# Same-engine ordering and paired scheduling of the attention, layer-norm and denominator steps in a hand-synchronised pre-LN graph-attention kernel

A Trainium2 kernel in raw Bass, reviewed for correctness before it was run.

## The reference

~~~python
import numpy as np
import jax
import jax.numpy as jnp
def _softmax(x, axis=-1):
    return jax.nn.softmax(x, axis=axis)
def _gelu(x):
    return jax.nn.gelu(x, approximate=True)
def _silu(x):
    return jax.nn.silu(x)
def _sigmoid(x):
    return jax.nn.sigmoid(x)
def _layernorm(x, axis=-1, eps=1e-5):
    m = jnp.mean(x, axis=axis, keepdims=True)
    v = jnp.var(x, axis=axis, keepdims=True)
    return (x - m) / jnp.sqrt(v + eps)
def _scatter_add(tgt, idx, src, axis=0):
    return tgt.at[idx].add(src)
def _segment_sum(src, seg, n):
    return jax.ops.segment_sum(src, seg, n)
kernel_name = 'mk_adj_preln_d1_adj_1024_567e30'
def setup_inputs(seed: int = 0):
    np.random.seed(seed)
    _w = jnp.asarray
    def _rec_inputs():
        import jax
        import jax.numpy as jnp
        _gk = jax.random.key(seed)
        x = -0.0003929 + 0.9999 * jax.random.normal(jax.random.fold_in(_gk, 1), (32, 512, 1024), jnp.float32)
        _a = jax.random.bernoulli(jax.random.fold_in(_gk, 2), 0.0625, (512, 512))
        _a = jnp.logical_or(_a, jnp.swapaxes(_a, -1, -2))
        _a = jnp.logical_or(_a, jnp.eye(512, dtype=bool))
        _af = _a.astype(jnp.float32)
        _af = _af * jax.random.uniform(jax.random.fold_in(_gk, 3), (512, 512), jnp.float32, 0.05, 0.198159)
        adj = _af
        return x, adj
    x, adj = _rec_inputs()
    def _L0_gnn_setup():
        import jax, jax.numpy as jnp
        import numpy as np
        NEG_SLOPE = 0.01
        key = jax.random.key(seed)
        k1, k2, k3, k4, k5 = jax.random.split(key, 5)
        B, C, N, O = (32, 512, 1024, 512)
        x = jax.random.normal(k1, (B, C, N), dtype=jnp.float32)
        wq = jax.random.normal(k2, (C,), dtype=jnp.float32) * (1.0 / np.sqrt(C))
        wk = jax.random.normal(k3, (C,), dtype=jnp.float32) * (1.0 / np.sqrt(C))
        wm = jax.random.normal(k4, (O, C), dtype=jnp.float32) * (1.0 / np.sqrt(C))
        bm = jax.random.normal(k5, (O,), dtype=jnp.float32) * 0.01
        return {'x': x, 'wq': wq, 'wk': wk, 'wm': wm, 'bm': bm}
    _L0_gnn_all = _L0_gnn_setup()
    _L0_gnn_in = {k: v for k, v in _L0_gnn_all.items() if k in ('wq', 'wk', 'bm', )}
    del _L0_gnn_all
    return {
        "x": x,
        "adj": adj,
        "L0_gnn_wq": _L0_gnn_in["wq"],
        "L0_gnn_wk": _L0_gnn_in["wk"],
        "L0_gnn_bm": _L0_gnn_in["bm"],
    }
def reference(x, adj, L0_gnn_wq, L0_gnn_wk, L0_gnn_bm):
    import jax
    import jax.numpy as jnp
    def _L0_gnn_ref(x, wq, wk, wm, bm):
        import jax, jax.numpy as jnp
        import numpy as np
        NEG_SLOPE = 0.01
        q = jnp.einsum('c,bcn->bn', wq, x)
        k = jnp.einsum('c,bcn->bn', wk, x)
        scores = q[:, None, :] + k[:, :, None]
        scores = jnp.where(scores > 0, scores, NEG_SLOPE * scores)
        att = jax.nn.softmax(scores, axis=-1)
        agg = jnp.einsum('bcn,bmn->bcm', x, att)
        out = jnp.einsum('oc,bcm->bom', wm, agg) + bm[None, :, None]
        return jax.nn.relu(out)
    h = jnp.maximum(_layernorm(x, axis=-1), 0.0)
    x = x + _L0_gnn_ref(h, L0_gnn_wq, L0_gnn_wk, adj, L0_gnn_bm)
    return x
_drawn_inputs = setup_inputs
def setup_inputs(seed=0):
    import zlib
    import numpy as np
    out = dict(_drawn_inputs(seed))
    spreads = {}
    factors = {'L0_gnn_wq': 8.0, 'L0_gnn_wk': 8.0, 'L0_gnn_bm': 8.0}
    for name, (base, spread) in spreads.items():
        noise = np.random.default_rng([zlib.crc32(name.encode()), seed]).standard_normal(out[name].shape)
        drawn = base * np.exp(spread * noise) if base else spread * noise
        out[name] = jnp.asarray(drawn.astype(out[name].dtype))
    for name, factor in factors.items():
        out[name] = (out[name] * factor).astype(out[name].dtype)
    return out
~~~

## The kernel before

This version failed with a data race:

~~~text
RaceCondition: Single-core race (core 0)
WRITE(xn) without proper synchronization with prior op READ(xn) which is DVE instruction #38, but this WRITE is only synchronized with DVE instructions through #36.
Prior Instruction I-1422 : DVE TensorScalarPtr wait:S[h_hi_ready]>=1 out=[dt.float16@h_sb_set+4096:[[8192, 128], [1, 1024]]] in=[dt.float32@xn_set:[[2048, 128], [1, 1024]], 0, dt.float16@h_sb_set:[[8192, 128], [1, 1024]]] op0=AluOpType.max reverse0=False op1=AluOpType.subtract reverse1=False apply_transpose=False is_tensor_scalar_addr=False is_scalar_tensor_tensor=True is_tensor_tensor_scan=False negate_second_output=False  update:S[h_ready]++1
Current Instruction I-1423 : DVE TensorScalarPtr out=[dt.float32@xn_set:[[2048, 128], [1, 1024]]] in=[dt.float32@x_sb_set+2048:[[12288, 128], [1, 1024]], dt.float32@mean_var_set+4:[[8, 128], [1, 1]], dt.float32@rstd_set+2:[[4, 128], [1, 1]]] op0=AluOpType.subtract reverse0=False op1=AluOpType.mult reverse1=False apply_transpose=False is_tensor_scalar_addr=False is_scalar_tensor_tensor=False is_tensor_tensor_scan=False negate_second_output=False  update:S[xn_ready]++1
~~~

~~~python
import concourse.bass as bass
from concourse import mybir
from contextlib import ExitStack
def preln_graph_attention_kernel(
    nc: bass.Bass,
    x: bass.AP,
    adj: bass.AP,
    wq: bass.AP,
    wk: bass.AP,
    bm: bass.AP,
    out: bass.AP,
):
    f32, f16, bf16, u32 = mybir.dt.float32, mybir.dt.float16, mybir.dt.bfloat16, mybir.dt.uint32
    ALU = mybir.AluOpType
    ACT = mybir.ActivationFunctionType
    AX = mybir.AxisListType
    NB, C, N = x.shape
    O = adj.shape[0]
    P = 128
    CT, OT, NT = C // P, O // P, N // P
    MH = 512
    HALVES = N // MH
    GROUPS = HALVES * OT
    XS = 3
    OB = 4
    WC = O + 2
    WB = WC // 2
    EPS = 1e-5
    SLOPE = 0.01
    ATT_SCALE = 2.0 ** 15
    Z_CAP = 80.0
    MIN_SCALE = 2.0 ** -120
    EXPONENT_BITS = 0x7F800000
    q_dram = nc.dram_tensor("q_row", [N], f32).ap()
    ab_dram = nc.dram_tensor("ab_rows", [2, N], f32).ap()
    ctx = ExitStack()
    with ctx:
        def sb(name, shape, dt):
            return ctx.enter_context(nc.sbuf_tensor(name, shape, dt))
        def sem(name):
            return ctx.enter_context(nc.semaphore(name))
        x_sb = sb("x_sb", [P, XS, CT, N], f32)
        h_sb = sb("h_sb", [P, 2, CT, N], f16)
        y_sb = sb("y_sb", [P, 2, 2, NT, WC], f16)
        att_sb = sb("att_sb", [P, 2, HALVES, 2, NT, MH], f16)
        w_sb = sb("w_sb", [P, 2, CT, WC], f16)
        rows = sb("rows", [P, 2, N], f32)
        xn = sb("xn", [P, 2, N], f32)
        att_a = sb("att_a", [P, 2, MH], f32)
        att_f = sb("att_f", [P, 2, MH], f32)
        relu_out = sb("relu_out", [P, 2, MH], f32)
        unused = sb("unused", [P, N], bf16)
        stats = sb("stats", [P, CT, 2, 6], f32)
        mean_var = sb("mean_var", [P, CT, 2], f32)
        var_eps = sb("var_eps", [P, CT], f32)
        minus_half = sb("minus_half", [P, CT], f32)
        three_halves = sb("three_halves", [P, CT], f32)
        eps = sb("eps", [P, CT], f32)
        rs0 = sb("rs0", [P, CT], f32)
        rs1 = sb("rs1", [P, CT], f32)
        rs2 = sb("rs2", [P, CT], f32)
        rs3 = sb("rs3", [P, CT], f32)
        rstd = sb("rstd", [P, CT], f32)
        qk_col = sb("qk_col", [P, 2, NT], f32)
        qmax = sb("qmax", [P, 3], f32)
        z_col = sb("z_col", [P, 2, NT], f32)
        r_col = sb("r_col", [P, NT], f32)
        e_col = sb("e_col", [P, 2, NT], f32)
        den = sb("den", [P, NT], f32)
        rden = sb("rden", [P, NT], f32)
        ab_col = sb("ab_col", [P, 2, NT], f32)
        bias = sb("bias", [P, OT], f32)
        out_scale = sb("out_scale", [P, OT], f32)
        qk_scale = sb("qk_scale", [P, 2], f32)
        prep = att_sb[:, :, :, :, :, :].rearrange("p a b c d e -> p (a b c d e)").bitcast(f32)
        adj_f = prep[:, 0:OT * C].rearrange("p (o c) -> p o c", o=OT)
        adj_s = prep[:, OT * C:2 * OT * C].rearrange("p (o c) -> p o c", o=OT)
        qk_all = prep[:, 2 * OT * C:2 * OT * C + 2 * C].rearrange("p (j c) -> p j c", j=2)
        at = 2 * OT * C + 2 * C
        ident = prep[:, at:at + P]
        qk_w = prep[:, at + P:at + P + 2 * CT].rearrange("p (j c) -> p j c", j=2)
        qk_ws = prep[:, at + P + 8:at + P + 8 + 2 * CT].rearrange("p (j c) -> p j c", j=2)
        amax = prep[:, at + P + 16:at + P + 22]
        amax_g = prep[:, at + P + 24:at + P + 30]
        pow2 = prep[:, at + P + 32:at + P + 38]
        inv2 = prep[:, at + P + 40:at + P + 46]
        psY = ctx.enter_context(nc.psum_tensor("psY", [P, 2, 2, 512], f32))
        psO = ctx.enter_context(nc.psum_tensor("psO", [P, OB, MH], f32))
        x_loaded = [[sem(f"x_loaded{o}_{p}") for p in range(2)] for o in range(CT)]
        x_stored = [sem(f"x_stored{o}") for o in range(OT)]
        s_w = sem("weights_loaded")
        s_prep = sem("prep_step")
        s_ident = sem("ident_ready")
        s_const = sem("const_ready")
        s_wT = sem("adj_transposed")
        s_whi = sem("w_hi_ready")
        s_w_ready = sem("w_ready")
        s_stats = sem("stats_ready")
        s_mv = sem("mean_var_ready")
        s_rs = sem("rstd_step")
        s_rstd = sem("rstd_ready")
        s_xn = sem("xn_ready")
        s_hhi = sem("h_hi_ready")
        s_h = sem("h_ready")
        s_ydone = sem("y_done")
        s_yhi = sem("y_hi_ready")
        s_y = sem("y_ready")
        s_qk = sem("qk_ready")
        s_qout = sem("q_in_dram")
        s_qbc = sem("q_spread")
        s_qmax = sem("qmax_step")
        s_z = sem("z_step")
        s_e = sem("e_ready")
        s_den = sem("den_ready")
        s_rden = sem("rden_ready")
        s_ab = sem("ab_ready")
        s_about = sem("ab_in_dram")
        s_abbc = sem("ab_spread")
        s_a = sem("att_a_ready")
        s_af = sem("att_f_ready")
        s_ahi = sem("att_hi_ready")
        s_att = sem("att_ready")
        s_odone = sem("out_done")
        s_relu = sem("out_bank_free")
        s_added = sem("relu_out_free")
        block = ctx.enter_context(nc.Block())
        def slots(eng, slot):
            slot(-1, 1)
            with eng.Fori(0, (NB - 2) // 2) as i:
                for par in range(2):
                    slot(eng.snap(2 * i + par), par)
            slot(NB - 2, 0)
            slot(NB - 1, 1)
        def last(s):
            return NB - 1 - s if isinstance(s, int) else 2
        def x_tile(eng, b, o, lo=0, hi=N):
            if isinstance(b, int):
                return x_sb[:, b % XS, o, lo:hi]
            return x_sb[:, bass.ds(b, 1), o, lo:hi]
        def x_slot(eng, b):
            return b if isinstance(b, int) else eng.snap(b % XS)
        @block.sync
        def _(sp):
            sp.dma_start(adj_f, adj.rearrange("(t p) c -> p t c", p=P)).then_inc(s_w, 16)
            for j, w in enumerate((wq, wk)):
                sp.dma_start(qk_all[:, j, :], w.rearrange("(a c) -> a c", a=1).broadcast_to([P, C])).then_inc(s_w, 16)
            def load_x(b, par, need_store):
                for o in range(CT):
                    if need_store is not None:
                        sp.wait_ge(x_stored[o], need_store)
                    src = x[b, o * P:(o + 1) * P, :] if isinstance(b, int) else \
                        x[bass.ds(b, 1), o * P:(o + 1) * P, :].rearrange("b p n -> p b n")
                    sp.dma_start(x_tile(sp, x_slot(sp, b), o), src).then_inc(x_loaded[o][par], 16)
            load_x(0, 0, None)
            load_x(1, 1, None)
            def slot(s, par):
                if last(s) >= 2 and not (isinstance(s, int) and s < 0):
                    load_x(s + 2, par, s * 16)
                if last(s) >= 1:
                    sp.wait_ge(s_qk, s + 2)
                    sp.dma_start(q_dram.rearrange("(p t) -> p t", t=NT), qk_col[:, 0, :]).then_inc(s_qout, 16)
                    sp.wait_ge(s_qout, (s + 2) * 16)
                    sp.wait_ge(s_att, (s + 1) * 2 * NT)
                    sp.dma_start(rows[:, 0, :], q_dram.rearrange("(a n) -> a n", a=1).broadcast_to([P, N]))\
                      .then_inc(s_qbc, 16)
                    sp.wait_ge(s_ab, s + 2)
                    sp.dma_start(ab_dram.rearrange("j (p t) -> p j t", t=NT), ab_col[:, :, :]).then_inc(s_about, 16)
                    sp.wait_ge(s_about, (s + 2) * 16)
                    sp.dma_start(rows[:, :, :],
                                 ab_dram.rearrange("(a j) n -> a j n", a=1).broadcast_to([P, 2, N]))\
                      .then_inc(s_abbc, 16)
                if not (isinstance(s, int) and s < 0):
                    xs = x_slot(sp, s)
                    for o in range(OT):
                        sp.wait_ge(s_added, s * GROUPS + (2 + GROUPS - OT + o + 1))
                        dst = out[s, o * P:(o + 1) * P, :] if isinstance(s, int) else \
                            out[bass.ds(s, 1), o * P:(o + 1) * P, :].rearrange("b p n -> p b n")
                        sp.dma_start(dst, x_tile(sp, xs, o)).then_inc(x_stored[o], 16)
            slots(sp, slot)
            for o in range(OT):
                sp.wait_ge(x_stored[o], 16 * NB)
        @block.gpsimd
        def _(pool):
            nc.gpsimd.memset(ident, 0.0).then_inc(s_ident, 1)
            nc.gpsimd.memset(minus_half[:, :], -0.5)
            nc.gpsimd.memset(three_halves[:, :], 1.5)
            nc.gpsimd.memset(eps[:, :], EPS).then_inc(s_const, 1)
            nc.gpsimd.memset(relu_out[:, 0, :], 0.0).then_inc(s_added, 1)
            nc.gpsimd.memset(relu_out[:, 1, :], 0.0).then_inc(s_added, 1)
            pool.wait_ge(s_ident, 1)
            nc.gpsimd.affine_select(out=ident, in_=ident, compare_op=ALU.not_equal, fill=1.0, base=0,
                                    pattern=[[-1, P]], channel_multiplier=1).then_inc(s_ident, 1)
            pool.wait_ge(s_const, 1)
            def inverse_root(b):
                pool.wait_ge(s_mv, b + 1)
                nc.gpsimd.tensor_tensor(var_eps[:, :], mean_var[:, :, 1], eps[:, :], ALU.add).then_inc(s_rs, 1)
                pool.wait_ge(s_rs, b * 6 + 1)
                nc.gpsimd.tensor_tensor(rs0[:, :], var_eps[:, :], minus_half[:, :], ALU.pow).then_inc(s_rs, 1)
                pool.wait_ge(s_rs, b * 6 + 2)
                nc.gpsimd.tensor_tensor(rs1[:, :], var_eps[:, :], rs0[:, :], ALU.mult).then_inc(s_rs, 1)
                pool.wait_ge(s_rs, b * 6 + 3)
                nc.gpsimd.tensor_tensor(rs2[:, :], rs1[:, :], rs0[:, :], ALU.mult).then_inc(s_rs, 1)
                pool.wait_ge(s_rs, b * 6 + 4)
                nc.gpsimd.tensor_tensor(rs3[:, :], rs2[:, :], minus_half[:, :], ALU.mult).then_inc(s_rs, 1)
                pool.wait_ge(s_rs, b * 6 + 5)
                nc.gpsimd.tensor_tensor(rs1[:, :], rs3[:, :], three_halves[:, :], ALU.add).then_inc(s_rs, 1)
                pool.wait_ge(s_rs, b * 6 + 6)
                nc.gpsimd.tensor_tensor(rstd[:, :], rs1[:, :], rs0[:, :], ALU.mult).then_inc(s_rstd, 1)
            inverse_root(0)
            def slot(s, par):
                if last(s) >= 2:
                    inverse_root(s + 2)
                if isinstance(s, int) and s < 0:
                    return
                xs = x_slot(pool, s)
                for g in range(GROUPS):
                    half, o = divmod(g, OT)
                    pool.wait_ge(s_relu, s * GROUPS + (CT + g + 1))
                    xt = x_tile(pool, xs, o, half * MH, (half + 1) * MH)
                    nc.gpsimd.tensor_tensor(xt, xt, relu_out[:, g % 2, :], ALU.add).then_inc(s_added, 1)
            slots(pool, slot)
        @block.scalar
        def _(act):
            act.dma_start(bias[:, :], bm.rearrange("(t p) -> p t", p=P), allow_slow_non_contiguous=True).then_inc(s_w, 16)
            for j, w in enumerate((wq, wk)):
                act.dma_start(qk_w[:, j, :], w.rearrange("(t p) -> p t", p=P), allow_slow_non_contiguous=True)\
                   .then_inc(s_w, 16)
            for c in range(CT):
                act.wait_ge(s_wT, c + 1)
                nc.scalar.activation(w_sb[:, 0, c, 0:O], psO[:, c, :], ACT.Copy).then_inc(s_whi, 1)
            def h_hi(b, o):
                act.wait_ge(s_xn, b * CT + (o + 1))
                nc.scalar.activation(h_sb[:, 0, o, :], xn[:, o % 2, :], ACT.Relu).then_inc(s_hhi, 1)
            def exps(b):
                act.wait_ge(s_z, b * 2 + 2)
                nc.scalar.activation(r_col[:, :], z_col[:, 1, :], ACT.Exp)
                nc.scalar.activation(e_col[:, 0, :], qk_col[:, 0, :], ACT.Exp, bias=qmax[:, 1:2])
                nc.scalar.activation(e_col[:, 1, :], qk_col[:, 0, :], ACT.Exp, bias=qmax[:, 2:3], scale=SLOPE)
                nc.scalar.activation(rows[:, 1, :], rows[:, 0, :], ACT.Exp, bias=qmax[:, 2:3], scale=SLOPE)
                nc.scalar.activation(rows[:, 0, :], rows[:, 0, :], ACT.Exp, bias=qmax[:, 1:2]).then_inc(s_e, 1)
            def a_part(b, half, t):
                i = half * NT + t
                if isinstance(b, int) and b == 0 and i < 2:
                    pass
                else:
                    act.wait_ge(s_af, b * 2 * NT + (i - 1))
                if t == 0:
                    act.wait_ge(s_abbc, b * 16 + 16)
                nc.scalar.activation(att_a[:, i % 2, :], rows[:, 0, half * MH:(half + 1) * MH], ACT.Copy,
                                     scale=e_col[:, 0, t:t + 1]).then_inc(s_a, 1)
            def att_hi(b, par, half, t):
                i = half * NT + t
                act.wait_ge(s_af, b * 2 * NT + (i + 1))
                nc.scalar.activation(att_sb[:, par, half, 0, t, :], att_f[:, i % 2, :], ACT.Copy)\
                  .then_inc(s_ahi, 1)
            def y_hi(b, par, t):
                act.wait_ge(s_ydone, b * NT + (t + 1))
                nc.scalar.activation(y_sb[:, par, 0, t, :].rearrange("p (j c) -> p j c", j=2),
                                     psY[:, t % 2, :, 0:WB], ACT.Copy).then_inc(s_yhi, 1)
            def relu(s, g):
                act.wait_ge(s_odone, s * GROUPS + (g + 1))
                act.wait_ge(s_added, s * GROUPS + (g + 1))
                nc.scalar.activation(relu_out[:, g % 2, :], psO[:, g % OB, :], ACT.Relu,
                                     bias=bias[:, g % OT:g % OT + 1],
                                     scale=out_scale[:, g % OT:g % OT + 1]).then_inc(s_relu, 1)
            for o in range(CT):
                h_hi(0, o)
            def slot(s, par):
                first = isinstance(s, int) and s < 0
                for t in range(NT):
                    if not first:
                        a_part(s, 1, t)
                        if t >= 1:
                            att_hi(s, par, 1, t - 1)
                    if last(s) >= 1:
                        y_hi(s + 1, 1 - par, t)
                if not first:
                    att_hi(s, par, 1, NT - 1)
                if last(s) >= 1:
                    exps(s + 1)
                if not first:
                    for g in range(3):
                        relu(s, g)
                if last(s) >= 2:
                    for o in range(CT):
                        h_hi(s + 2, o)
                if not first:
                    for g in range(3, 5):
                        relu(s, g)
                if last(s) >= 1:
                    for t in range(NT):
                        a_part(s + 1, 0, t)
                        if t >= 1:
                            att_hi(s + 1, 1 - par, 0, t - 1)
                        if t == 4 and not first:
                            relu(s, 5)
                    att_hi(s + 1, 1 - par, 0, NT - 1)
                elif not first:
                    relu(s, 5)
                if not first:
                    relu(s, 6)
                    relu(s, 7)
            slots(act, slot)
        @block.vector
        def _(dve):
            dve.wait_ge(s_w, 16 * 6)
            for o in range(OT):
                nc.vector.reduce_max(amax[:, o:o + 1], adj_f[:, o, :], AX.X, apply_absolute_value=True)
            for j in range(2):
                step = nc.vector.reduce_max(amax[:, OT + j:OT + j + 1], qk_all[:, j, :], AX.X,
                                            apply_absolute_value=True)
            step.then_inc(s_prep, 1)
            dve.wait_ge(s_prep, 1)
            nc.vector.tensor_scalar(amax_g, amax, MIN_SCALE, None, ALU.max).then_inc(s_prep, 1)
            dve.wait_ge(s_prep, 2)
            nc.vector.tensor_scalar(pow2.bitcast(u32), amax_g.bitcast(u32), EXPONENT_BITS, None,
                                    ALU.bitwise_and).then_inc(s_prep, 1)
            dve.wait_ge(s_prep, 3)
            nc.vector.reciprocal(inv2, pow2).then_inc(s_prep, 1)
            nc.vector.tensor_scalar(out_scale[:, :], pow2[:, 0:OT], 1.0 / ATT_SCALE, None, ALU.mult)
            nc.vector.tensor_copy(qk_scale[:, :], pow2[:, OT:OT + 2])
            dve.wait_ge(s_prep, 4)
            for o in range(OT):
                nc.vector.tensor_scalar(adj_s[:, o, :], adj_f[:, o, :], inv2[:, o:o + 1], None, ALU.mult)
            for j in range(2):
                step = nc.vector.tensor_scalar(qk_ws[:, j, :], qk_w[:, j, :], inv2[:, OT + j:OT + j + 1], None,
                                               ALU.mult)
            step.then_inc(s_prep, 1)
            dve.wait_ge(s_prep, 5)
            nc.vector.tensor_copy(w_sb[:, 0, :, O:WC].rearrange("p c j -> p j c"), qk_ws).then_inc(s_prep, 1)
            dve.wait_ge(s_prep, 6)
            nc.vector.tensor_tensor(w_sb[:, 1, :, O:WC].rearrange("p c j -> p j c"), qk_ws,
                                    w_sb[:, 0, :, O:WC].rearrange("p c j -> p j c"), ALU.subtract)
            for c in range(CT):
                dve.wait_ge(s_whi, c + 1)
                nc.vector.tensor_tensor(w_sb[:, 1, c, 0:O], psO[:, c, :], w_sb[:, 0, c, 0:O], ALU.subtract)\
                  .then_inc(s_relu, 1)
            def layer_stats(b, par):
                xs = x_slot(dve, b)
                for o in range(CT):
                    dve.wait_ge(x_loaded[o][par], b * 8 + (16 - 8 * par))
                    for j in range(2):
                        step = nc.vector.bn_stats(stats[:, o, j, :],
                                                  x_tile(dve, xs, o, j * 512, (j + 1) * 512))
                step.then_inc(s_stats, 1)
                dve.wait_ge(s_stats, b + 1)
                dve.nop(nofuse=True)
                for o in range(CT):
                    step = nc.vector.bn_aggr(mean_var[:, o, :], stats[:, o, :, :].rearrange("p a b -> p (a b)"))
                step.then_inc(s_mv, 1)
            def layer_norm(b):
                xs = x_slot(dve, b)
                dve.wait_ge(s_rstd, b + 1)
                for o in range(CT + 1):
                    if o < CT:
                        nc.vector.tensor_scalar(xn[:, o % 2, :] if isinstance(b, int) else xn[:, o % 2:o % 2 + 1, :],
                                                x_tile(dve, xs, o), mean_var[:, o, 0:1], rstd[:, o:o + 1],
                                                ALU.subtract, ALU.mult).then_inc(s_xn, 1)
                    if o >= 1:
                        dve.wait_ge(s_hhi, b * CT + o)
                        nc.vector.scalar_tensor_tensor(h_sb[:, 1, o - 1, :], xn[:, (o - 1) % 2, :], 0.0,
                                                       h_sb[:, 0, o - 1, :], ALU.max, ALU.subtract)\
                          .then_inc(s_h, 1)
            def att_sum(b, half, t):
                i = half * NT + t
                if t == 0:
                    dve.wait_ge(s_abbc, b * 16 + 16)
                dve.wait_ge(s_a, b * 2 * NT + (i + 1))
                nc.vector.scalar_tensor_tensor(att_f[:, i % 2, :], rows[:, 1, half * MH:(half + 1) * MH],
                                               e_col[:, 1, t:t + 1], att_a[:, i % 2, :], ALU.mult, ALU.max)\
                  .then_inc(s_af, 1)
            def att_lo(b, par, half, t):
                i = half * NT + t
                dve.wait_ge(s_ahi, b * 2 * NT + (i + 1))
                nc.vector.tensor_tensor(att_sb[:, par, half, 1, t, :], att_f[:, i % 2, :],
                                        att_sb[:, par, half, 0, t, :], ALU.subtract).then_inc(s_att, 1)
            def y_lo(b, par, t):
                dve.wait_ge(s_ydone, b * NT + (t + 1))
                step = nc.vector.tensor_tensor(qk_col[:, :, t], psY[:, t % 2, 1, WB - 2:WB], qk_scale[:, :], ALU.mult)
                if t == NT - 1:
                    step.then_inc(s_qk, 1)
                dve.wait_ge(s_yhi, b * NT + (t + 1))
                nc.vector.tensor_tensor(y_sb[:, par, 1, t, :].rearrange("p (j c) -> p j c", j=2),
                                        psY[:, t % 2, :, 0:WB],
                                        y_sb[:, par, 0, t, :].rearrange("p (j c) -> p j c", j=2),
                                        ALU.subtract).then_inc(s_y, 1)
            def q_max(b):
                dve.wait_ge(s_qbc, b * 16 + 16)
                nc.vector.reduce_max(qmax[:, 0:1], rows[:, 0, :], AX.X).then_inc(s_qmax, 1)
                dve.wait_ge(s_qmax, b + 1)
                nc.vector.tensor_scalar(z_col[:, 0, :], qk_col[:, 1, :], qmax[:, 0:1], 1.0 - SLOPE,
                                        ALU.add, ALU.mult).then_inc(s_z, 1)
                nc.vector.tensor_scalar(qmax[:, 1:2], qmax[:, 0:1], -1.0, None, ALU.mult)
                nc.vector.tensor_scalar(qmax[:, 2:3], qmax[:, 0:1], -SLOPE, None, ALU.mult)
                dve.wait_ge(s_z, b * 2 + 1)
                nc.vector.tensor_scalar(z_col[:, 1, :], z_col[:, 0, :], Z_CAP, None, ALU.min).then_inc(s_z, 1)
            def denominators(b):
                dve.wait_ge(s_e, b + 1)
                for t in range(NT):
                    step = nc.vector.scalar_tensor_tensor(unused[:, :], rows[:, 0, :], r_col[:, t:t + 1],
                                                          rows[:, 1, :], ALU.mult, ALU.max,
                                                          accum_out=den[:, t:t + 1])
                step.then_inc(s_den, 1)
                dve.wait_ge(s_den, b + 1)
                nc.vector.reciprocal(rden[:, :], den[:, :]).then_inc(s_rden, 1)
                dve.wait_ge(s_rden, b + 1)
                nc.vector.tensor_scalar(ab_col[:, 1, :], rden[:, :], ATT_SCALE, None, ALU.mult)
                nc.vector.scalar_tensor_tensor(ab_col[:, 0, :], rden[:, :], ATT_SCALE, r_col[:, :],
                                               ALU.mult, ALU.mult).then_inc(s_ab, 1)
            layer_stats(0, 0)
            layer_norm(0)
            def slot(s, par):
                first = isinstance(s, int) and s < 0
                for t in range(NT):
                    if not first:
                        att_sum(s, 1, t)
                        if t >= 1:
                            att_lo(s, par, 1, t - 1)
                    if last(s) >= 1:
                        y_lo(s + 1, 1 - par, t)
                if not first:
                    att_lo(s, par, 1, NT - 1)
                if last(s) >= 2:
                    layer_stats(s + 2, par)
                if last(s) >= 1:
                    q_max(s + 1)
                    denominators(s + 1)
                if last(s) >= 2:
                    layer_norm(s + 2)
                if last(s) >= 1:
                    for t in range(NT):
                        att_sum(s + 1, 0, t)
                        if t >= 1:
                            att_lo(s + 1, 1 - par, 0, t - 1)
                    att_lo(s + 1, 1 - par, 0, NT - 1)
            slots(dve, slot)
        @block.tensor
        def _(pe):
            pe.wait_ge(s_ident, 2)
            pe.wait_ge(s_prep, 5)
            for c in range(CT):
                for o in range(OT):
                    step = nc.tensor.transpose(psO[:, c, o * P:(o + 1) * P], adj_s[:, o, c * P:(c + 1) * P], ident)
                step.then_inc(s_wT, 1)
            pe.wait_ge(s_relu, CT)
            def y_gemm(b):
                for t in range(NT):
                    if not (isinstance(b, int) and b == 0 and t < 2):
                        pe.wait_ge(s_y, b * NT + (t - 1))
                    for c in range(CT):
                        if t == 0:
                            pe.wait_ge(s_h, b * CT + (c + 1))
                        for n, (hp, wp) in enumerate(((0, 0), (0, 1), (1, 0))):
                            for j in range(2):
                                step = nc.tensor.matmul(psY[:, t % 2, j, 0:WB], h_sb[:, hp, c, t:N:NT],
                                                        w_sb[:, wp, c, j * WB:(j + 1) * WB],
                                                        start=(c == 0 and n == 0), stop=(c == CT - 1 and n == 2))
                    step.then_inc(s_ydone, 1)
            def out_gemm(s, par):
                for g in range(GROUPS):
                    half, o = divmod(g, OT)
                    pe.wait_ge(s_relu, s * GROUPS + (g + 1))
                    for t in range(NT):
                        if g == 0:
                            pe.wait_ge(s_y, s * NT + (t + 1))
                        if o == 0:
                            pe.wait_ge(s_att, s * 2 * NT + (half * NT + t + 1))
                        for n, (yp, ap) in enumerate(((0, 0), (0, 1), (1, 0))):
                            step = nc.tensor.matmul(psO[:, g % OB, :], y_sb[:, par, yp, t, o * P:(o + 1) * P],
                                                    att_sb[:, par, half, ap, t, :],
                                                    start=(t == 0 and n == 0), stop=(t == NT - 1 and n == 2))
                    step.then_inc(s_odone, 1)
            def slot(s, par):
                if last(s) >= 1:
                    y_gemm(s + 1)
                if not (isinstance(s, int) and s < 0):
                    out_gemm(s, par)
            slots(pe, slot)
_INS = ['x', 'adj', 'L0_gnn_wq', 'L0_gnn_wk', 'L0_gnn_bm']
def kernel(**inputs):
    import numpy as _np
    import concourse.bacc as _bacc
    from concourse import mybir as _mybir
    from concourse.bass_utils import run_bass_kernel_spmd as _run
    nc = _bacc.Bacc("TRN2", target_bir_lowering=False, num_devices=1)
    arrays, args = {}, []
    for name in _INS:
        a = _np.ascontiguousarray(inputs[name])
        arrays[f"in_{name}_dram"] = a
        args.append(nc.dram_tensor(f"in_{name}_dram", a.shape, _mybir.dt.from_np(a.dtype), kind="ExternalInput").ap())
    shape = _np.shape(inputs['x'])
    args.append(nc.dram_tensor("out_0_dram", shape, _mybir.dt.float32, kind="ExternalOutput").ap())
    preln_graph_attention_kernel(nc, *args)
    r = _run(nc, [arrays], core_ids=[0])
    return r.results[0]["out_0_dram"]
~~~

## The change

The change orders buffer reuse on the Vector engine with semaphores, after the detector reported a write to `xn` that was not ordered behind the previous read. Layer-norm and attention work is issued in pairs of tiles, so that each two-deep buffer (`xn`, `att_f`) is rewritten only after a wait on `s_h` or `s_att` that covers its last reader. The Scalar engine's program is regrouped in the same pairs so that both engines stay in step. The dummy output `unused` gets two slots, and `s_den` now counts every denominator step instead of one per batch.

~~~diff
--- before.py
+++ after.py
@@ -48,9 +48,9 @@
         xn = sb("xn", [P, 2, N], f32)
         att_a = sb("att_a", [P, 2, MH], f32)
         att_f = sb("att_f", [P, 2, MH], f32)
         relu_out = sb("relu_out", [P, 2, MH], f32)
-        unused = sb("unused", [P, N], bf16)
+        unused = sb("unused", [P, 2, N], bf16)
         stats = sb("stats", [P, CT, 2, 6], f32)
         mean_var = sb("mean_var", [P, CT, 2], f32)
         var_eps = sb("var_eps", [P, CT], f32)
         minus_half = sb("minus_half", [P, CT], f32)
@@ -266,17 +266,19 @@
             for o in range(CT):
                 h_hi(0, o)
             def slot(s, par):
                 first = isinstance(s, int) and s < 0
-                for t in range(NT):
+                for t in range(0, NT, 2):
                     if not first:
                         a_part(s, 1, t)
-                        if t >= 1:
-                            att_hi(s, par, 1, t - 1)
+                        a_part(s, 1, t + 1)
+                        att_hi(s, par, 1, t)
                     if last(s) >= 1:
                         y_hi(s + 1, 1 - par, t)
-                if not first:
-                    att_hi(s, par, 1, NT - 1)
+                    if not first:
+                        att_hi(s, par, 1, t + 1)
+                    if last(s) >= 1:
+                        y_hi(s + 1, 1 - par, t + 1)
                 if last(s) >= 1:
                     exps(s + 1)
                 if not first:
                     for g in range(3):
@@ -287,15 +289,15 @@
                 if not first:
                     for g in range(3, 5):
                         relu(s, g)
                 if last(s) >= 1:
-                    for t in range(NT):
+                    for t in range(0, NT, 2):
                         a_part(s + 1, 0, t)
-                        if t >= 1:
-                            att_hi(s + 1, 1 - par, 0, t - 1)
+                        a_part(s + 1, 0, t + 1)
+                        att_hi(s + 1, 1 - par, 0, t)
+                        att_hi(s + 1, 1 - par, 0, t + 1)
                         if t == 4 and not first:
                             relu(s, 5)
-                    att_hi(s + 1, 1 - par, 0, NT - 1)
                 elif not first:
                     relu(s, 5)
                 if not first:
                     relu(s, 6)
@@ -350,23 +352,27 @@
                 step.then_inc(s_mv, 1)
             def layer_norm(b):
                 xs = x_slot(dve, b)
                 dve.wait_ge(s_rstd, b + 1)
-                for o in range(CT + 1):
-                    if o < CT:
+                for pair in range(0, CT, 2):
+                    for o in (pair, pair + 1):
+                        if not (isinstance(b, int) and b == 0 and o < 2):
+                            dve.wait_ge(s_h, b * CT + (o - 1))
                         nc.vector.tensor_scalar(xn[:, o % 2, :] if isinstance(b, int) else xn[:, o % 2:o % 2 + 1, :],
                                                 x_tile(dve, xs, o), mean_var[:, o, 0:1], rstd[:, o:o + 1],
                                                 ALU.subtract, ALU.mult).then_inc(s_xn, 1)
-                    if o >= 1:
-                        dve.wait_ge(s_hhi, b * CT + o)
-                        nc.vector.scalar_tensor_tensor(h_sb[:, 1, o - 1, :], xn[:, (o - 1) % 2, :], 0.0,
-                                                       h_sb[:, 0, o - 1, :], ALU.max, ALU.subtract)\
+                    for o in (pair, pair + 1):
+                        dve.wait_ge(s_hhi, b * CT + (o + 1))
+                        nc.vector.scalar_tensor_tensor(h_sb[:, 1, o, :], xn[:, o % 2, :], 0.0,
+                                                       h_sb[:, 0, o, :], ALU.max, ALU.subtract)\
                           .then_inc(s_h, 1)
             def att_sum(b, half, t):
                 i = half * NT + t
                 if t == 0:
                     dve.wait_ge(s_abbc, b * 16 + 16)
                 dve.wait_ge(s_a, b * 2 * NT + (i + 1))
+                if not (isinstance(b, int) and b == 0 and i < 2):
+                    dve.wait_ge(s_att, b * 2 * NT + (i - 1))
                 nc.vector.scalar_tensor_tensor(att_f[:, i % 2, :], rows[:, 1, half * MH:(half + 1) * MH],
                                                e_col[:, 1, t:t + 1], att_a[:, i % 2, :], ALU.mult, ALU.max)\
                   .then_inc(s_af, 1)
             def att_lo(b, par, half, t):
@@ -396,13 +402,14 @@
                 nc.vector.tensor_scalar(z_col[:, 1, :], z_col[:, 0, :], Z_CAP, None, ALU.min).then_inc(s_z, 1)
             def denominators(b):
                 dve.wait_ge(s_e, b + 1)
                 for t in range(NT):
-                    step = nc.vector.scalar_tensor_tensor(unused[:, :], rows[:, 0, :], r_col[:, t:t + 1],
-                                                          rows[:, 1, :], ALU.mult, ALU.max,
-                                                          accum_out=den[:, t:t + 1])
-                step.then_inc(s_den, 1)
-                dve.wait_ge(s_den, b + 1)
+                    if not (isinstance(b, int) and b == 0 and t < 2):
+                        dve.wait_ge(s_den, b * NT + (t - 1))
+                    nc.vector.scalar_tensor_tensor(unused[:, t % 2, :], rows[:, 0, :], r_col[:, t:t + 1],
+                                                   rows[:, 1, :], ALU.mult, ALU.max,
+                                                   accum_out=den[:, t:t + 1]).then_inc(s_den, 1)
+                dve.wait_ge(s_den, b * NT + NT)
                 nc.vector.reciprocal(rden[:, :], den[:, :]).then_inc(s_rden, 1)
                 dve.wait_ge(s_rden, b + 1)
                 nc.vector.tensor_scalar(ab_col[:, 1, :], rden[:, :], ATT_SCALE, None, ALU.mult)
                 nc.vector.scalar_tensor_tensor(ab_col[:, 0, :], rden[:, :], ATT_SCALE, r_col[:, :],
@@ -410,30 +417,32 @@
             layer_stats(0, 0)
             layer_norm(0)
             def slot(s, par):
                 first = isinstance(s, int) and s < 0
-                for t in range(NT):
+                for t in range(0, NT, 2):
                     if not first:
                         att_sum(s, 1, t)
-                        if t >= 1:
-                            att_lo(s, par, 1, t - 1)
+                        att_sum(s, 1, t + 1)
+                        att_lo(s, par, 1, t)
                     if last(s) >= 1:
                         y_lo(s + 1, 1 - par, t)
-                if not first:
-                    att_lo(s, par, 1, NT - 1)
+                    if not first:
+                        att_lo(s, par, 1, t + 1)
+                    if last(s) >= 1:
+                        y_lo(s + 1, 1 - par, t + 1)
                 if last(s) >= 2:
                     layer_stats(s + 2, par)
                 if last(s) >= 1:
                     q_max(s + 1)
                     denominators(s + 1)
                 if last(s) >= 2:
                     layer_norm(s + 2)
                 if last(s) >= 1:
-                    for t in range(NT):
+                    for t in range(0, NT, 2):
                         att_sum(s + 1, 0, t)
-                        if t >= 1:
-                            att_lo(s + 1, 1 - par, 0, t - 1)
-                    att_lo(s + 1, 1 - par, 0, NT - 1)
+                        att_sum(s + 1, 0, t + 1)
+                        att_lo(s + 1, 1 - par, 0, t)
+                        att_lo(s + 1, 1 - par, 0, t + 1)
             slots(dve, slot)
         @block.tensor
         def _(pe):
             pe.wait_ge(s_ident, 2)
~~~

## The check

The check is the build for the chip, then a run in the instruction-level simulator with its race detector on. The run must end, and the outputs must be finite and agree with the reference within bounds. The ways it can end:

A. it passes
B. a data race: two accesses to the same memory (SBUF, PSUM or DRAM) that nothing orders, a PSUM bank conflict among them
C. a semaphore race: a wait that different increments can meet, or an increment or clear that is not ordered with a wait and can change what the wait sees
D. deadlock or hang: instructions wait on each other for ever, whether the build finds the cycle, the simulator stops, or the run times out
E. NaN or inf turns up in an output or on the way
F. wrong values: finite, but they differ from the reference by more than the check allows
G. a read of memory that was never written or still holds another tile's data, or an access out of bounds
H. the build refuses the kernel: no space, an operand or instruction that the hardware rules do not allow, or a check of the builder such as low-precision accumulation
I. the chip stops the program with an error

## The review, before the run

The old report fixes the detector's rule. Two adjacent DVE instructions, a read of `xn` and then a write of it, were a race because no semaphore had brought DVE's own progress past #36. Program order on DVE therefore does not count, even for this write-after-read with identical patterns. Every reuse on DVE has to meet that rule.

**Repaired places**
- `xn`: `dve.wait_ge(s_h, b * CT + (o - 1))` covers the subtract at o-2. At o=0 and o=1 of a later batch, 4b-1 and 4b cover o=2 and o=3 of the previous batch. ACT's reads are covered by the `s_hhi` waits. Safe.
- `att_f`: `s_att >= 16b+i-1` means `att_lo(i-2)` is done. That step waited for `att_hi(i-2)`. Safe.
- `att_a`: `s_af >= 16b+i-1` covers `att_sum(i-2)`. Safe.
- `unused`: `s_den >= 8b+t-1` covers step t-2. The reciprocal waits for 8b+8, matching eight increments per batch. `den` is protected through `s_rden`.

**Deadlock**
- Each pair runs on ACT as a(t), a(t+1), hi(t), hi(t+1). On DVE it runs as sum(t), sum(t+1), lo(t), lo(t+1). Every self-wait names an earlier instruction.
- In `y_gemm`, PE needs `s_y` from t-2 only, and `y_lo` keeps its order.
- `relu(s, 5)` after t=4 needs group 5 and the add of group 3, both reachable. No cycle found.

**Other buffers**
- `stats`, `mean_var`, `rstd`, `rden`, `ab_col`, `qmax` and `z_col` are closed through `s_rstd`, `s_mv`, `s_stats`, `s_e` or `s_abbc`.
- `h_sb`, `y_sb` and `att_sb` are released by `s_ydone` or `s_odone` before being rewritten.
- The x slots are released by `x_stored`. `s_relu` starts with four DVE increments, and the waits allow for them.
- SBUF comes to about 206,000 bytes per partition, below the roughly 208 KiB the Trainium skill's SBUF page gives. PSUM uses all eight banks.
- The numerics are unchanged: 2^15 scaling keeps attention within fp16, and the cap of 80 keeps `den` finite.

**Least trusted: `exps` on ACT, which the change does not touch.** Its last two instructions are:

`nc.scalar.activation(rows[:, 1, :], rows[:, 0, :], ACT.Exp, bias=qmax[:, 2:3], scale=SLOPE)`
`nc.scalar.activation(rows[:, 0, :], rows[:, 0, :], ACT.Exp, bias=qmax[:, 1:2]).then_inc(s_e, 1)`

The first reads `rows[:, 0, :]` and the second overwrites it. No semaphore stands between them, and only the last instruction of `exps` increments one.

For batch 0, ACT has run four weight copies, four `h_hi` and eight `y_hi`, so `exps` is activations 17 to 21. Its only wait is `s_z >= 2`. DVE's newest knowledge of ACT at that point is `s_yhi >= 8`, which is activation 16. Activation 21 therefore writes what activation 20 reads, with ACT known only through 16. This is the old `xn` report again, on another engine. The Trainium skill's VectorE page also gives a ScalarE case where back-to-back order did not protect a dependent operand, so there is little reason to expect ACT to be exempt.

**Second doubt: two engines reading one PSUM bank.** In `y_lo`, the `qk_col` product reads `psY[:, t % 2, 1, WB - 2:WB]` after `s_ydone` alone. ACT's `y_hi` reads the same bank after the same `s_ydone`. The Trainium skill's PSUM page says read against read on one bank and quadrant also collides. A detector that checks this would stop earlier, in `slot(-1, 1)` at t=0, with the same class of failure.

The kernel passes only if the detector accepts the `exps` pair on ACT and concurrent PSUM reads are allowed.

Chances: A 13%, B 79%, C 2%, D 2%, E 0.5%, F 2%, G 0.5%, H 0.8%, I 0.2%.
Forecast: B.

## The result

The version failed with a data race.

~~~text
PsumBankConflict: PSUM bank conflict (core 0): Activation READ(psY) and the earlier DVE READ(psY) both use PSUM bank 1, partitions 0-31, and nothing orders them: the earlier instruction is DVE instruction #44 and engine Activation is only synchronized with DVE instructions through #43. Two engines may not access one 2048-byte PSUM bank within the same 32-partition quadrant at the same time, reads included and whether or not their bytes overlap (here partitions 0-127 on DVE and 0-127 on Activation): the bank is one single-ported RAM per partition and the hardware does not arbitrate. On trn2 the NEFF runs to completion and NRT reports TRAINIUM_NC_ERROR_TYPE_PSUM_COLLISION (NRT_EXEC_COMPLETED_WITH_ERR, code 1004), a colliding read can return corrupted data and a colliding Activation or DVE write is mostly dropped; measured for every pairing of a PE write, an Activation read or write and a DVE read or write in one block, clean across quadrants and across banks. Order the two with a semaphore wait, or put them on different banks. (neuron-cc's scheduler fences such pairs, in a pass concourse does not run; Tile serializes the accesses to each PSUM bank.)
Prior Instruction I-1434 : DVE TensorTensor wait:S[y_done]>=1 out=[dt.float32@qk_col_set:[[16, 128], [8, 2]]] in=[dt.float32@psY_set+767:[[2048, 128], [1, 2]], dt.float32@qk_scale_set:[[2, 128], [1, 2]]] op=AluOpType.mult 
Current Instruction I-706 : ACT Activation wait:S[y_done]>=1 out=[dt.float16@y_sb_set:[[16448, 128], [1, 514]]] in=[dt.float32@psY_set:[[2048, 128], [512, 2], [1, 257]], 0, 1, 0] func=ActivationFunctionType.Copy  update:S[y_hi_ready]++1
~~~

## The repair

A later version passed the same check. Against the failing version:

~~~diff
--- before.py
+++ after.py
@@ -381,11 +381,10 @@
                 nc.vector.tensor_tensor(att_sb[:, par, half, 1, t, :], att_f[:, i % 2, :],
                                         att_sb[:, par, half, 0, t, :], ALU.subtract).then_inc(s_att, 1)
             def y_lo(b, par, t):
-                dve.wait_ge(s_ydone, b * NT + (t + 1))
+                dve.wait_ge(s_yhi, b * NT + (t + 1))
                 step = nc.vector.tensor_tensor(qk_col[:, :, t], psY[:, t % 2, 1, WB - 2:WB], qk_scale[:, :], ALU.mult)
                 if t == NT - 1:
                     step.then_inc(s_qk, 1)
-                dve.wait_ge(s_yhi, b * NT + (t + 1))
                 nc.vector.tensor_tensor(y_sb[:, par, 1, t, :].rearrange("p (j c) -> p j c", j=2),
                                         psY[:, t % 2, :, 0:WB],
                                         y_sb[:, par, 0, t, :].rearrange("p (j c) -> p j c", j=2),
~~~

## Which parts matter

Each of these was run through the same check:

- only the part of the repair at lines 384 to 384 (from `dve.wait_ge(s_ydone, b * NT + (t + 1))`) of the failing version: passed the check
- only the part of the repair at lines 388 to 388 (from `dve.wait_ge(s_yhi, b * NT + (t + 1))`) of the failing version: failed with a data race, as before

## Why

The fault is in two waits on the same semaphore. On DVE, `y_lo` begins with `dve.wait_ge(s_ydone, b * NT + (t + 1))` and then reads `psY[:, t % 2, 1, WB - 2:WB]` for the `qk_col` product. On ACT, `y_hi` has `act.wait_ge(s_ydone, b * NT + (t + 1))` and then reads `psY[:, t % 2, :, 0:WB]`. Both engines are released by the same increment from the Tensor engine. Nothing orders one read against the other.

The addresses share a bank. `psY` is `[P, 2, 2, 512]` in f32, so each `[t % 2, j]` slice is one 2048-byte bank, numbered `2 * (t % 2) + j`. With `O = 512`, `WC = 514` and `WB = 257`, so `WB - 2` is 255. For an even `t`, the DVE read starts at element 512 + 255 = 767, which is the `psY_set+767` in the message: bank 1. ACT reads 257 columns at offsets 0 and 512, which is banks 0 and 1. The shared bank is bank 1, on all 128 partitions.

Both instructions show `wait:S[y_done]>=1`. That value means b = 0 and t = 0, the first trip of `slot(-1, 1)`.

The DVE numbers agree with this. Weight preparation issues 6 + 1 + 1 + 1 + 2 + 6 + 1 + 1 + 4 = 23 compute instructions. `layer_stats(0, 0)` adds 8 `bn_stats` and 4 `bn_aggr`, and `layer_norm(0)` adds 8, which makes 43. Instruction #43 is the last `h_sb` subtract, which raises `s_h` to 4. The Tensor engine waits for that before its last matmuls at t = 0, and those lead to `s_ydone`. ACT therefore knows DVE through #43. The product is #44, and no semaphore tells ACT about it before its own read.

The change did not create this. The waits in `y_lo` and `y_hi` are untouched, and in `slot(-1, 1)` the regrouped loops still issue them in the order t = 0 to 7. By the same count, the old report stopped the run inside `layer_norm(0)`: its prior instruction #38 is the first subtract of the old order. That is before #44, so the earlier failure hid this one.

The repair replaces the wait at the head of `y_lo` with `dve.wait_ge(s_yhi, b * NT + (t + 1))`. `s_yhi` is incremented by the ACT copy itself, so the product now starts only after ACT has finished reading the bank. This also covers the matmul, because `y_hi` had waited for the same count of `s_ydone`. The real accesses are separated, so it is a cure and not a silencing of the check.

The runs of parts agree. Line 384 alone passed. Removing the second wait at line 388 alone failed with a data race. Once line 384 waits on `s_yhi`, the wait at 388 asks for a value already reached, so removing it is tidying.

The passing version leaves `exps` as it was. There, the write of `rows[:, 0, :]` directly after an ACT instruction that reads it drew no report, unlike the adjacent DVE read and write of `xn`. The evidence does not settle why the detector treats the two cases differently.

## On a chip

Yes, when the two reads touch the bank at the same time, which can happen because both are released by the same semaphore. The Trainium skill's PSUM page measured ScalarE reads against VectorE reads on one bank and quadrant: the run ends with status 1004 and colliding reads mostly return wrong data, with less of a small read affected. The tool's message gives the same status and says a colliding read can return corrupted data; no run of this kernel on a chip is shown.

## The review in hindsight

The letter was right, and the second doubt named the actual fault: the `qk_col` product and `y_hi` reading one `psY` bank "after the same `s_ydone`", first met "in `slot(-1, 1)` at t=0". The step that found it was comparing the waits of two engines on one bank and applying the read-against-read rule.

The flaw is the ranking. The review put `exps` first, on the strength of "there is little reason to expect ACT to be exempt". The old report showed only a DVE case, and the skill's ScalarE case is a read of a value just written, while `exps` overwrites what was just read. The later version passed with `exps` unchanged, so that prediction was wrong for this check.

The review had itself placed the bank conflict earlier in the run, which was a reason to rank it first: `y_lo(0, 0, 0)` and `y_hi(0, 0, 0)` run before `exps(0)` on their engines. The bank conflict comes first whatever the detector thinks of `exps`, and it rests on a rule the skill states outright.

## What to carry to other kernels

When two engines read the same PSUM bank and quadrant, check that a semaphore orders one read after the other. Waiting on the same matmul count releases both together, and read against read on one bank and quadrant is a conflict even for two columns. Work out bank numbers from the tile's shape and its place in PSUM, because a small slice can share its bank with a full-width copy.

When a change repairs one reported race, look for further faults after the point where the earlier run stopped, including in lines the change leaves alone.
